# A change to a kernel

A Trainium2 kernel in raw Bass. Each change is traced through the code before it is run; then its result is given, and at the end why.

## The inputs

From the reference program:

~~~python
kernel_name = 'mk_seq_postln_d2_jaxref_r8_1fc8ea'
~~~

The reference program's inputs, by name, type and shape:

~~~text
L0_attn_x: float32 [4, 512, 128]
L0_attn_wq: float32 [16, 64, 128]
L0_attn_wk: float32 [16, 64, 128]
L0_attn_wv: float32 [16, 64, 128]
L0_attn_wo: float32 [128, 1024]
L0_ffn_Wg: float32 [128, 8]
L0_ffn_W1: float32 [8, 128, 256]
L0_ffn_W2: float32 [8, 256, 128]
L1_attn_norm_weight: float32 [128]
L1_attn_Wk: float32 [64, 128]
L1_attn_Wv: float32 [128, 128]
L1_attn_Wq: float32 [64, 128]
L1_attn_eta: float32 [64]
L1_attn_Wout: float32 [128, 128]
L1_ffn_rw1: float32 [128, 128]
L1_ffn_rb1: float32 [128]
L1_ffn_rw2: float32 [128, 8]
L1_ffn_rb2: float32 [8]
L1_ffn_we1: float32 [8, 128, 512]
L1_ffn_be1: float32 [8, 512]
L1_ffn_we2: float32 [8, 512, 128]
L1_ffn_be2: float32 [8, 128]
~~~

## The kernel

This version passes the check below. Parts that the changes do not touch are left out, as marked.

~~~python
import concourse.bass as bass
from concourse import mybir
from contextlib import ExitStack
def seq_postln_kernel(nc, ins, out, scratch):
    f32 = mybir.dt.float32
    u32 = mybir.dt.uint32
    ALU = mybir.AluOpType
    ACT = mybir.ActivationFunctionType
    AX = mybir.AxisListType
    ds = bass.ds
    B, S, D, H, E_DIM = 4, 512, 128, 16, 64
    P = 128
    ST = S // P
    NT = B * ST
    HP = H // 2
    UNITS = 2 * ST
    EX = 8
    F1, F2 = 256, 512
    F = 64
    EPS_LN, EPS_RMS, ETA_MIN = 1e-5, 1e-6, 1e-6
    CH = 16
    NCH = S // CH
    GC = CH + 2
    SC = CH + 4
    RHO_STEP = CH - 4
    START_TAU = 2.0 ** -13
    with ExitStack() as ctx:
        def sb(name, shape, dt=f32, scope=ctx):
            return scope.enter_context(nc.sbuf_tensor(name, shape, dt))
        def sem(name):
            return ctx.enter_context(nc.semaphore(name))
        ident = sb("ident", [P, P])
# ... lines 33 to 52 left out
        hidden = sb("hidden", [P, 2, F2 // P, S])
# ... lines 54 to 69 left out
        with ExitStack() as A:
# ... lines 71 to 77 left out
            ones = sb("ones", [P, F], scope=A)
# ... lines 79 to 92 left out
            means = sb("means", [P, ST, 3], scope=A)
            kg_b = sb("kg_b", [F, NCH, 2, CH], scope=A)
            vT_b = sb("vT_b", [P, S], scope=A)
            kg_all = sb("kg_all", [F, NCH, B, 2 * CH], scope=A)
            vT_all = sb("vT_all", [P, NCH, B, CH], scope=A)
            gram_kg = sb("gram_kg", [2 * CH, S], scope=A)
            gram_v = sb("gram_v", [CH, S], scope=A)
            tA, tG, tV, tVc, tH, tKg, tgg, tvv, tC, tB = (sb(n, [P, CH, CH], scope=A) for n in
                                                          "tA tG tV tVc tH tKg tgg tvv tC tB".split())
            tM = sb("tM", [P, CH, 3], scope=A)
            tZ = sb("tZ", [P, CH, CH, GC], scope=A)
            tmp_z = sb("tmp_z", [P, CH, CH, CH], scope=A)
            tR = sb("tR", [P, 2, CH, CH], scope=A)
            tVC = sb("tVC", [P, 2, CH], scope=A)
            zc = sb("zc", [B, 2, CH, CH, GC], scope=A)
            vc = sb("vc", [B, 2, 2, CH], scope=A)
            a_diag = sb("a_diag", [B * CH, 2, B, CH], scope=A)
            na = sb("na", [B * CH, 2, CH], scope=A)
            gg_rows = sb("gg_rows", [2 * CH, 2, B, F], scope=A)
            vv_rows = sb("vv_rows", [2 * CH, 2, B, D], scope=A)
            mem = sb("mem", [F, B, D], scope=A)
            prods = sb("prods", [P, 4, B, CH], scope=A)
# ... lines 115 to 126 left out
            rho_rep = sb("rho_rep", [F, B], scope=A)
            w_out = sb("w_out", [B, 2, CH], scope=A)
            w_rows = sb("w_rows", [2 * CH, B, F], scope=A)
            memT = sb("memT", [P, B, F], scope=A)
            mw = sb("mw", [F, B, D], scope=A)
        with ExitStack() as A:
            be1T = sb("be1T", [P, EX, F2 // P], scope=A)
# ... lines 134 to 141 left out
        banks = [ctx.enter_context(nc.psum_tensor(f"bank{i}", [P, 512], f32)) for i in range(8)]
# ... lines 143 to 145 left out
        proj_done, proj_kept, scores_done, dve_seen, pool_seen, act_seen, masked_done = map(
            sem, "proj_done proj_kept scores_done dve_seen pool_seen act_seen masked_done".split())
# ... lines 148 to 155 left out
        mem_loaded, kv_done, k_low, k_exped, kv_kept, q_done, q_kept, kv_sent, T_kept, T_staged, gram_done, gram_kept = map(
            sem, "mem_loaded kv_done k_low k_exped kv_kept q_done q_kept kv_sent T_kept T_staged gram_done gram_kept".split())
        tabs_in, tabs_made, tabs_sent, rep_used, qn_done, prods_made, start_done, start_made, state_in = map(
            sem, "tabs_in tabs_made tabs_sent rep_used qn_done prods_made start_done start_made state_in".split())
        y_made, w2_made, w_made, T_made, tau_made, var_now, rho_made, rho_out, rho_kept, mem_scaled = map(
            sem, "y_made w2_made w_made T_made tau_made var_now rho_made rho_out rho_kept mem_scaled".split())
        pe_seen, w_scaled, wT_done, w_rows_made, mem_added, mem_made, mem_set, root_made, pool_steps = map(
            sem, "pe_seen w_scaled wT_done w_rows_made mem_added mem_made mem_set root_made pool_steps".split())
        rep_in = [sem("rep_in0"), sem("rep_in1")]
        memT_done, memT_kept, mw_done, mw_kept, mo_done, mo_kept = map(
            sem, "memT_done memT_kept mw_done mw_kept mo_done mo_kept".split())
        d_loaded, h1_done, h1_kept, gate_b_staged, gateT_done, gateT_kept, be_done, be_kept, stored, rms_var, rms_normed = map(
            sem, "d_loaded h1_done h1_kept gate_b_staged gateT_done gateT_kept be_done be_kept stored rms_var rms_normed".split())
        class Mixture:
            def __init__(self, n, width, func, w1_d, w2_d):
                self.tiles, self.func, self.w1_d, self.w2_d, self.width = width // P, func, w1_d, w2_d, width
                self.got = [sem(f"mix{n}_weights0"), sem(f"mix{n}_weights1")]
                self.h_done, self.h_kept = sem(f"mix{n}_h_done"), sem(f"mix{n}_h_kept")
                self.y_done, self.y_kept = sem(f"mix{n}_y_done"), sem(f"mix{n}_y_kept")
        mix1 = Mixture(1, F1, ACT.Relu, ins["W1"], ins["W2"])
        mix2 = Mixture(2, F2, ACT.Silu, ins["we1"], ins["we2"])
        MIX_UNITS = 2 * B
        FREE = B + 1
        def unit_width(u):
            return P * (u % ST + 1)
        def flat(ap):
            return ap.rearrange("p a d -> p (a d)")
        class Chain:
            def __init__(self, eng, counter):
                self.eng, self.counter, self.base, self.n = eng, counter, 0, 0
            def __call__(self, instruction):
                self.n += 1
                instruction.then_inc(self.counter, 1)
                self.eng.wait_ge(self.counter, self.base + self.n)
        LOADS = 10 * 16
        SENT = 6 * 16
        CHUNK_IN = (5 + 2 * B) * 16
        block = ctx.enter_context(nc.Block())
        @block.sync
        def _(sp):
            for dst, src in ((wq[:, :, :], "wq"), (wk[:, :, :], "wk"), (xT[:, :], "xT"), (ident[:, :], "ident"),
                             (mask[:, :], "mask"), (wvT[:, 0:HP * P], "wvT"), (woT[:, :, :], "woT"),
                             (x_rows[:, :, :], "x_rows"), (wg[:, :], "wg"), (iota8[:, :], "iota8")):
                sp.dma_start(dst, ins[src]).then_inc(loaded, 16)
            def mixture_weights(m):
                with sp.Fori(0, EX // 2) as ep:
                    for slot in range(2):
                        sp.wait_ge(m.y_done, ep * MIX_UNITS + (slot * B + 1))
                        sp.dma_start(w1[:, slot, 0:m.width],
                                     m.w1_d[:, ds(ep * 2 + slot, 1), :].rearrange("p e f -> p (e f)")).then_inc(m.got[slot], 16)
                        sp.dma_start(w2[:, slot, 0:m.tiles, :],
                                     m.w2_d[:, ds(ep * 2 + slot, 1), :, :].rearrange("p e a d -> p (e a) d")).then_inc(m.got[slot], 16)
            sp.sem_inc(mix1.y_done, FREE)
            mixture_weights(mix1)
# ... lines 210 to 233 left out
            with sp.Fori(0, NCH // 2) as cp:
                for half in range(2):
                    sp.wait_ge(rep_used, cp * 2 + (half + 1))
                    c = cp * 2 + half
                    def of_chunk(name):
                        a = scratch[name].rearrange("(b c) z -> c b z", b=B)[ds(c, 1), :, :]
                        return a.rearrange("c b z -> (c b) z")
# ... lines 241 to 247 left out
                    for dst, src in ((gg_rows[0:CH, half, :, :], "g"), (gg_rows[CH:2 * CH, half, :, :], "gm"),
                                     (vv_rows[0:CH, half, :, :], "vt")):
                        steps = scratch[src].rearrange("(b c j) f -> c j b f", b=B, j=CH)[ds(c, 1), :, :, :]
                        sp.dma_start(dst, steps.rearrange("c j b f -> (c j) b f")).then_inc(rep_in[half], 16)
            sp.wait_ge(mo_kept, B)
            for dst, src in ((be1T[:, :, :], "be1T"), (be2[:, :], "be2"), (rw1[:, :], "rw1"), (rw2[:, :], "rw2"),
                             (rb1[:, :], "rb1"), (rb2[:, :], "rb2")):
                sp.dma_start(dst, ins[src]).then_inc(d_loaded, 16)
            sp.sem_inc(mix2.y_done, FREE)
            mixture_weights(mix2)
# ... lines 258 to 261 left out
        def _(pool):
# ... lines 263 to 268 left out
            def norm_sequence(n, b, keep_T):
                pool.wait_ge(var_made, n * B + b + 1)
                pool.tensor_tensor(rstd[:, :], var_eps[:, :], neg_half[:, :], ALU.pow).then_inc(rstd_made, 1)
                pool.wait_ge(rows_normed, n * B + b + 1)
                pool.sem_inc(pool_seen, 1)
                pool.tensor_copy(x_rows[:, ds(b * ST, ST), :], norm_rows[:, :, :]).then_inc(rows_stored, 1)
                if keep_T is not None:
                    pool.wait_ge(seqT_kept, keep_T * B + b + 1)
                    pool.sem_inc(pool_seen, 1)
                    pool.tensor_copy(xT[:, ds(b * S, S)], seqT[:, :]).then_inc(xT_stored, 1)
            for free in (seq_staged, xT_stored, rows_stored, T_staged):
                pool.sem_inc(free, 1)
            with pool.Fori(0, B) as b:
                pool.wait_ge(scores_done, b * (HP * UNITS) + 1)
                pool.sem_inc(pool_seen, 1)
                pool.tensor_copy(xT_b[:, :], xT[:, ds(b * S, S)]).then_inc(seq_staged, 1)
                with pool.Fori(0, HP + 1) as p:
                    pool.wait_ge(proj_done, (b * (HP + 1) + p) * 3 + 1)
                    pool.sem_inc(pool_seen, 1)
                    pool.tensor_copy(flat(qk_pair[:, :, :]), qk_all[:, ds(p * (2 * D), 2 * D)]).then_inc(pair_staged, 1)
                norm_sequence(0, b, 0)
            with pool.Fori(0, B) as b:
                norm_sequence(1, b, None)
                pool.wait_ge(rms_var, b + 1)
                pool.tensor_tensor(rstd[:, :], var_eps[:, :], neg_half[:, :], ALU.pow).then_inc(rstd_made, 1)
                pool.wait_ge(T_kept, b + 1)
                pool.sem_inc(pool_seen, 1)
                pool.tensor_copy(kg_all[:, :, ds(b, 1), :].rearrange("p c b j -> p (c b) j"),
                                 kg_b[:, :, :, :].rearrange("p c a j -> p c (a j)"))
                pool.tensor_copy(vT_all[:, :, ds(b, 1), :].rearrange("p c b j -> p (c b) j"),
                                 vT_b[:, :].rearrange("p (c j) -> p c j", j=CH)).then_inc(T_staged, 1)
            pool.wait_ge(mem_set, 1)
            with pool.Fori(0, NCH // 2) as cp:
                for n in range(2 * CH):
                    t = n % CH
# ... lines 304 to 307 left out
                    pool.sem_inc(pool_seen, 1)
                    pool.tensor_scalar(var_m[:, :], tau2[:, col], -EPS_LN, tau2[:, t + 1:t + 2], ALU.mult, ALU.add).then_inc(pool_steps, 1)
                    pool.wait_ge(pool_steps, at + 1)
                    pool.sem_inc(pool_seen, 1)
                    pool.tensor_scalar(var_e[:, t + 1:t + 2], tau2[:, t + 1:t + 2], EPS_LN, var_m[:, :], ALU.mult, ALU.add).then_inc(var_now, 1)
                    if t == RHO_STEP + 1:
                        pool.wait_ge(rho_kept, cp * 2 + n // CH + 1)
                        pool.tensor_tensor(mem[:, :, :], mem[:, :, :], rho_rep[:, :].unsqueeze(2).to_broadcast([F, B, D]),
                                           ALU.mult).then_inc(mem_scaled, 1)
            pool.wait_ge(rep_used, NCH + 2)
            pool.tensor_tensor(rho[:, 0:1], tau2[:, 0:1], neg_half[0:B, 0:1], ALU.pow).then_inc(root_made, 1)
            with pool.Fori(0, B) as b:
                norm_sequence(2, b, 2)
            with pool.Fori(0, B) as b:
                pool.wait_ge(gate_made, 2)
                pool.wait_ge(gateT_done, b + 1)
                pool.sem_inc(pool_seen, 1)
                pool.tensor_copy(gate_b[:, :, :], gate[:, ds(b * ST, ST), :]).then_inc(gate_b_staged, 1)
            with pool.Fori(0, B) as b:
                norm_sequence(3, b, None)
        @block.tensor
        def _(pe):
            def transpose_rows(src, bank, n, b):
                for st in range(ST):
                    t = pe.transpose(bank[:, st * P:(st + 1) * P], src[:, st, :], ident[:, :])
                t.then_inc(rows_T, 1)
# ... lines 334 to 343 left out
                def queries(p, hh):
                    n = b * (HP + 1) + p
                    if hh == 0:
                        pe.wait_ge(pair_staged, n + 1)
                    pe.wait_ge(proj_kept, n * 3 + (hh + 1))
                    pe.matmul(proj_bank[:, :], qk_pair[:, hh, :], xT_b[:, :], start=True,
                              stop=True).then_inc(proj_done, 1)
                def values(p):
                    pe.wait_ge(proj_kept, (b * (HP + 1) + p) * 3 + 3)
                    for k in range(ST):
                        m = pe.matmul(proj_bank[:, k * P:(k + 1) * P], xT_b[:, k * P:(k + 1) * P],
                                      wvT[:, ds(p * P, P)], start=True, stop=True)
                    m.then_inc(proj_done, 1)
# ... lines 357 to 364 left out
                    def scores(u):
                        hh, qt = divmod(u, ST)
                        if u >= 3:
                            pe.wait_ge(masked_done, it * UNITS + (u - 2))
                        pe.matmul(s_bank[u % 3][:, 0:unit_width(u)], query[:, hh, qt * P:(qt + 1) * P],
                                  xT_b[:, 0:unit_width(u)], start=True, stop=True).then_inc(scores_done, 1)
                    def transposes(u):
                        pe.wait_ge(probs_done, it * UNITS + (u + 1))
                        if u >= 2:
                            pe.wait_ge(probsT_kept, it * UNITS + (u - 1))
                        for k in range(u % ST + 1):
                            t = pe.transpose(t_bank[u % 2][:, k * P:(k + 1) * P], probs[:, u % 3, k * P:(k + 1) * P],
                                             ident[:, :])
                        t.then_inc(transposed, 1)
# ... lines 379 to 408 left out
            def mixture(m):
                H_BANKS = 4
                with pe.Fori(0, EX // 2) as ep:
                    for j in range(MIX_UNITS + 1):
                        slot, nb = divmod(j, B)
                        if j < MIX_UNITS:
                            if nb == 0:
                                pe.wait_ge(m.got[slot], ep * 32 + 32)
                            for ft in range(m.tiles):
                                n = j * m.tiles + ft
                                pe.wait_ge(m.h_kept, ep * (MIX_UNITS * m.tiles) + n + 1)
                                pe.matmul(banks[n % H_BANKS][:, :], w1[:, slot, ft * P:(ft + 1) * P],
                                          xT[:, nb * S:(nb + 1) * S], start=True, stop=True).then_inc(m.h_done, 1)
                        if j >= 1:
                            slot = (j - 1) // B
                            pe.wait_ge(m.h_kept, ep * (MIX_UNITS * m.tiles) + (j * m.tiles + H_BANKS))
                            pe.wait_ge(m.y_kept, ep * MIX_UNITS + j)
                            for st in range(ST):
                                for ft in range(m.tiles):
                                    y = pe.matmul(banks[4 + (j - 1) % 2][:, st * D:(st + 1) * D],
                                                  hidden[:, (j - 1) % 2, ft, st * P:(st + 1) * P], w2[:, slot, ft, :],
                                                  start=(ft == 0), stop=(ft == m.tiles - 1))
                            y.then_inc(m.y_done, 1)
# ... lines 432 to 453 left out
                              start=True, stop=True)
                    m = pe.matmul(banks[1][0:CH, steps], vT_b[:, steps], vT_b[:, steps], start=True, stop=True)
                m.then_inc(gram_done, 1)
            pe.wait_ge(T_staged, B + 1)
            with pe.Fori(0, NCH // 2) as cp:
                for half in range(2):
                    c = cp * 2 + half
                    pe.wait_ge(mem_made, c + 1)
                    for b in range(B):
                        m = pe.matmul(banks[0][:, b * 2 * CH:(b + 1) * 2 * CH], mem[:, b, :],
                                      kg_all[:, ds(c, 1), b, :].rearrange("p c j -> p (c j)"), start=True, stop=True)
                    m.then_inc(qn_done, 1)
                    pe.wait_ge(prods_made, c + 1)
                    pe.matmul(banks[1][0:B * CH, 0:B * CH], prods[:, 0, :, :].rearrange("p b j -> p (b j)"),
                              vT_all[:, ds(c, 1), :, :].rearrange("p c b j -> p (c b j)"), start=True, stop=True)
# ... lines 469 to 474 left out
                    pe.sem_inc(pe_seen, 1)
                    pe.matmul(banks[5][0:B, 0:CH * SC], of_sequence[:, :], spread[:, :, :].rearrange("p u s -> p (u s)"),
                              start=True, stop=True).then_inc(state_in, 1)
                    pe.wait_ge(rho_made, c + 1)
                    pe.sem_inc(pe_seen, 1)
                    pe.matmul(banks[2][0:F, 0:B], ones[0:B, :], rho_diag[:, :], start=True, stop=True).then_inc(rho_out, 1)
                    pe.wait_ge(w_scaled, c + 1)
                    pe.sem_inc(pe_seen, 1)
                    pe.transpose(banks[3][0:2 * CH, 0:B], w_out[:, :, :].rearrange("p a j -> p (a j)"),
                                 ident[0:B, 0:B]).then_inc(wT_done, 1)
                    pe.wait_ge(w_rows_made, c + 1)
                    pe.sem_inc(pe_seen, 1)
                    for b in range(B):
                        m = pe.matmul(banks[4][0:F, b * D:(b + 1) * D], w_rows[:, b, :], vv_rows[:, half, b, :], start=True,
                                      stop=True)
                    m.then_inc(mem_added, 1)
            pe.wait_ge(rho_made, NCH + 1)
            pe.matmul(banks[2][0:F, 0:B], ones[0:B, :], rho_diag[:, :], start=True, stop=True).then_inc(rho_out, 1)
            for b in range(B):
                m = pe.transpose(banks[5][:, b * F:(b + 1) * F], mem[:, b, :], ident[0:F, 0:F])
            m.then_inc(memT_done, 1)
            pe.wait_ge(memT_kept, 1)
# ... lines 497 to 532 left out
        def _(dve):
            link = Chain(dve, chain)
            def norm_sequence(n, b):
                rows = x_rows[:, ds(b * ST, ST), :]
                for st in range(ST):
                    i = dve.bn_stats(bn[:, st, :], x_rows[:, ds(b * ST + st, 1), :].rearrange("p a d -> p (a d)"))
                link(i)
                dve.sem_inc(dve_seen, 1)
                for st in range(ST):
                    i = dve.bn_aggr(mv[:, st, :], bn[:, st, :])
                link(i)
                dve.tensor_scalar(var_eps[:, :], mv[:, :, 1], EPS_LN, None, ALU.add).then_inc(var_made, 1)
                dve.wait_ge(rows_stored, n * B + b + 1)
                dve.wait_ge(rows_T, n * B + b + 1 if n < 3 else 3 * B + 1)
                dve.wait_ge(rstd_made, rstds(n, b))
                for st in range(ST):
                    i = dve.tensor_scalar(norm_rows[:, st, :],
                                          x_rows[:, ds(b * ST + st, 1), :].rearrange("p a d -> p (a d)"), mv[:, st, 0:1],
                                          rstd[:, st:st + 1], ALU.subtract, ALU.mult)
                i.then_inc(rows_normed, 1)
            def rstds(n, b):
                return (b + 1) if n == 0 else (B + 2 * b + 1) if n == 1 else (n + 1) * B + b + 1
# ... lines 555 to 576 left out
            def mixture(m):
                with dve.Fori(0, EX // 2) as ep:
                    for j in range(MIX_UNITS):
                        slot, nb = divmod(j, B)
                        dve.wait_ge(m.y_done, ep * MIX_UNITS + j + FREE + 1)
                        dve.wait_ge(m.y_kept, ep * MIX_UNITS + max(j - 3, 0) + 2)
                        for st in range(ST):
                            i = nb * ST + st
                            y = dve.scalar_tensor_tensor(out=x_rows[:, i, :], in0=banks[4 + j % 2][:, st * D:(st + 1) * D],
                                                         scalar=gate[:, i, ds(ep * 2 + slot, 1)], in1=x_rows[:, i, :],
                                                         op0=ALU.mult, op1=ALU.add)
                        y.then_inc(m.y_kept, 1)
# ... lines 589 to 594 left out
            with dve.Fori(0, B) as b:
                def keep_queries(p):
                    for hh in range(2):
                        dve.wait_ge(proj_done, (b * (HP + 1) + p) * 3 + (hh + 2))
                        dve.tensor_copy(query[:, hh, :], proj_bank[:, :]).then_inc(proj_kept, 1)
                keep_queries(0)
                with dve.Fori(0, HP) as p:
                    it = b * HP + p
                    def mask_max(u):
                        W = unit_width(u)
                        if u >= 2:
                            dve.wait_ge(exp_done, it * UNITS + (u - 1))
                        dve.wait_ge(scores_done, it * UNITS + (u + 2))
                        dve.sem_inc(dve_seen, 1)
                        dve.tensor_tensor_reduce(out=masked[:, u % 2, 0:W], in0=s_bank[u % 3][:, 0:W],
                                                 in1=mask[:, S - W:S], scale=-0.125, scalar=3.0e38, op0=ALU.add,
                                                 op1=ALU.min, accum_out=row_stats[:, u, 0:1]).then_inc(masked_done, 1)
                    def normalise(u):
                        W = unit_width(u)
                        dve.wait_ge(exp_done, it * UNITS + (u + 1))
                        dve.reciprocal(row_stats[:, u, 2:3], row_stats[:, u, 1:2]).then_inc(recip_done, 1)
                        dve.wait_ge(recip_done, it * UNITS + (u + 1))
                        dve.tensor_scalar(probs[:, u % 3, 0:W], probs[:, u % 3, 0:W], row_stats[:, u, 2:3], None,
                                          ALU.mult).then_inc(probs_done, 1)
# ... lines 619 to 628 left out
                    dst = flat(x_rows[:, ds(b * ST, ST), :])
                    dve.tensor_tensor(dst, y_bank[:, :], dst, ALU.add).then_inc(y_kept, 1)
                dve.wait_ge(y_kept, (b + 1) * HP + 1)
                link.base, link.n = b * 2, 0
# ... lines 633 to 638 left out
            mixture(mix1)
            dve.wait_ge(mix1.y_kept, EX * B + 2)
            base = 2 * B + link.n
            for dst, value in ((ones, 1.0), (vv_rows, 1.0), (a_diag, 0.0), (mem, 0.0), (tau, 1.0), (tau2, 1.0), (var_e, EPS_LN)):
                dve.memset(dst[(slice(None),) * len(dst.shape)], value)
            for i, value in enumerate((-2.0, 2.0 / (F * D), -1.0, 1.0)):
                m = dve.memset(col_scale[:, i:i + 1], value)
            m.then_inc(mem_set, 1)
            dve.wait_ge(mem_set, 1)
            link.base, link.n = base, 0
            dve.wait_ge(mem_loaded, 7 * 16)
# ... lines 650 to 655 left out
            with dve.Fori(0, B) as b:
# ... lines 657 to 668 left out
                dve.wait_ge(kv_done, b + 1)
                dve.tensor_scalar(flat(k_exp[:, :, :]), proj_bank[:, 0:ST * F], 0.0, None, ALU.min).then_inc(k_low, 1)
                dve.wait_ge(k_exped, 2 * b + 1)
                dve.wait_ge(kv_sent, b * SENT + 1)
# ... lines 673 to 677 left out
                dve.tensor_scalar(q_exp[:, 1, :], t_bank[1][0:F, :], 0.0, None, ALU.min).then_inc(k_low, 1)
                dve.wait_ge(T_staged, b + 1)
                dve.wait_ge(gram_done, b + 1)
                dve.sem_inc(dve_seen, 1)
# ... lines 682 to 713 left out
            def by_u(ap):
                return ap.unsqueeze(2).to_broadcast([P, CH, CH])
            def by_j(ap):
                return ap.unsqueeze(1).to_broadcast([P, CH, CH])
            def tt(out, a, c, op):
                return dve.tensor_tensor(out, a, c, op)
            def stt(out, a, scalar, c, op0, op1):
                return dve.scalar_tensor_tensor(out=out, in0=a, scalar=scalar, in1=c, op0=op0, op1=op1)
# ... lines 722 to 741 left out
            def diagonal(ap):
                return ap[:, 0:CH * CH:CH + 1]
            dve.tensor_scalar(tVC[:, 0, :], diagonal(flat(tV[:, :, :])), -1.0, None, ALU.mult)
            dve.tensor_scalar(tVC[:, 1, :], diagonal(flat(tB[:, :, :])), 1.0 / (F * D), None, ALU.mult).then_inc(tabs_made, 1)
            CUBE = [P, CH, CH, CH]
            tt(tmp_z[:, :, :, :], tR[:, 0, :, :].rearrange("p u j -> p j u").unsqueeze(3).to_broadcast(CUBE),
# ... lines 748 to 760 left out
            dve.tensor_reduce(out=of_sequence[:, :], in_=both.rearrange("p (b u) -> p b u", b=B), axis=AX.X,
                              op=ALU.add).then_inc(mem_set, 1)
            dve.wait_ge(mem_set, 2)
            dve.wait_ge(T_staged, B + 1)
            PER_HALF = 6 + 5 * (CH - 1) + 1 + 3 + 1
            dve.sem_inc(rep_used, 2)
            dve.sem_inc(mem_made, 1)
            dve.sem_inc(tau_made, 1)
            dve.sem_inc(var_now, 1)
            with dve.Fori(0, NCH // 2) as cp:
                for half in range(2):
                    link.base, link.n = base + cp * (2 * PER_HALF) + half * PER_HALF, 0
                    c = cp * 2 + half
                    n0 = cp * (2 * CH) + half * CH
                    dve.wait_ge(qn_done, c + 1)
                    dve.sem_inc(dve_seen, 1)
                    qh = banks[0][:, 0:B * 2 * CH].rearrange("p (b a j) -> p b a j", a=2, j=CH)
                    v_now = vT_all[:, ds(c, 1), :, :].rearrange("p c b j -> p (c b) j")
                    tt(prods[:, 1, :, :], qh[:, :, 0, :], v_now, ALU.mult)
                    tt(prods[:, 2, :, :], qh[:, :, 1, :], v_now, ALU.mult)
                    link(dve.tensor_copy(prods[:, 0, :, :], qh[:, :, 0, :]))
                    tt(prods[:, 3, :, :], prods[:, 0, :, :], prods[:, 0, :, :], ALU.mult).then_inc(prods_made, 1)
                    dve.wait_ge(rep_in[half], cp * CHUNK_IN + CHUNK_IN)
                    dve.wait_ge(start_done, c + 1)
                    dve.sem_inc(dve_seen, 1)
# ... lines 786 to 790 left out
                    tt(spread[:, :, :], start[:, :].unsqueeze(1).to_broadcast([B * CH, CH, SC]),
                       of_step[:, :].unsqueeze(2).to_broadcast([B * CH, CH, SC]), ALU.mult).then_inc(start_made, 1)
                    dve.wait_ge(state_in, c + 1)
                    dve.sem_inc(dve_seen, 1)
                    link(dve.tensor_copy(state[:, :, :].rearrange("p u s -> p (u s)"), banks[5][0:B, 0:CH * SC]))
                    link(stt(floor[:, 0:1], vc[:, half, 0, 0:1], tau2[:, 0:1], state[:, 0, CH + 2:CH + 3], ALU.mult, ALU.add))
                    for j in range(CH):
# ... lines 798 to 801 left out
                        if j > 0:
                            dve.wait_ge(chain, link.base + link.n)
                        stt(y[:, col], tau[:, col], state[:, j, CH:CH + 1], floor[:, col], ALU.mult, ALU.max).then_inc(y_made, 1)
                        dve.wait_ge(y_made, n + 1)
                        stt(w_sq[:, col], floor[:, col], -1.0, y[:, col], ALU.mult, ALU.add).then_inc(w2_made, 1)
                        dve.wait_ge(w2_made, n + 1)
                        dve.wait_ge(var_now, n + 1)
                        stt(rest[:, col], w_sq[:, col], vc[:, half, 1, col], var_e[:, col], ALU.mult, ALU.add).then_inc(chain, 1)
                        link.n += 1
                        if j < CH - 1:
# ... lines 812 to 833 left out
                        if j == RHO_STEP:
                            dve.wait_ge(chain, link.base + link.n)
                            link(dve.reciprocal(rho[:, 0:1], tau[:, col]))
                            link(dve.tensor_scalar(rho[:, 0:1], rho[:, 0:1], START_TAU, None, ALU.mult))
                            tt(rho[:, 1:2], rho[:, 0:1], rho[:, 0:1], ALU.mult).then_inc(chain, 1)
                            link.n += 1
                            dve.tensor_scalar(rho_diag[:, :], ident[0:B, 0:B], rho[:, 0:1], None, ALU.mult).then_inc(rho_made, 1)
                    dve.wait_ge(T_made, n0 + CH)
                    dve.wait_ge(tau_made, n0 + CH + 1)
                    dve.wait_ge(var_now, n0 + CH + 1)
                    dve.sem_inc(dve_seen, 1)
                    dve.tensor_scalar(tau2[:, 0:1], tau2[:, CH:CH + 1], rho[:, 1:2], None, ALU.mult)
                    dve.tensor_scalar(var_e[:, 0:1], var_e[:, CH:CH + 1], rho[:, 1:2], None, ALU.mult)
                    link(dve.tensor_scalar(tau[:, 0:1], tau[:, CH:CH + 1], rho[:, 0:1], None, ALU.mult))
                    dve.wait_ge(wT_done, c + 1)
                    dve.sem_inc(dve_seen, 1)
                    tt(w_rows[:, :, :], gg_rows[:, half, :, :], banks[3][0:2 * CH, 0:B].unsqueeze(2).to_broadcast([2 * CH, B, F]),
                       ALU.mult).then_inc(w_rows_made, 1)
                    dve.wait_ge(mem_scaled, c + 1)
                    dve.wait_ge(mem_added, c + 1)
                    dve.sem_inc(dve_seen, 1)
                    tt(flat(mem[:, :, :]), flat(mem[:, :, :]), banks[4][0:F, :], ALU.add).then_inc(mem_made, 1)
                    dve.sem_inc(rep_used, 1)
            assert link.n == PER_HALF, link.n
            base = base + NCH * PER_HALF
            link.base, link.n = base, 0
            dve.wait_ge(root_made, 1)
            dve.tensor_scalar(rho_diag[:, :], ident[0:B, 0:B], rho[:, 0:1], None, ALU.mult).then_inc(rho_made, 1)
            dve.wait_ge(memT_done, 1)
            dve.tensor_copy(flat(memT[:, :, :]), banks[5][:, 0:B * F]).then_inc(memT_kept, 1)
            dve.wait_ge(mw_done, 1)
            dve.wait_ge(rho_kept, NCH + 1)
            tt(mw[:, :, :], banks[4][0:F, :].rearrange("p (b d) -> p b d", b=B),
               rho_rep[:, :].unsqueeze(2).to_broadcast([F, B, D]), ALU.mult).then_inc(mw_kept, 1)
            dve.wait_ge(rows_stored, 2 * B + 1)
            for b in range(B):
# ... lines 870 to 897 left out
        def _(act):
            def keep_logits(n, b):
                act.wait_ge(logits_done, n * B + b + 2)
                act.sem_inc(act_seen, 1)
                act.activation(logits[:, ds(b * ST, ST), :], pv_bank[:, 0:ST * EX].rearrange("p (a d) -> p a d", d=EX),
                               ACT.Copy).then_inc(logits_kept, 1)
            act.preload_act_table(ACT.Exp)
            with act.Fori(0, B) as b:
                def keep_values(p):
                    act.wait_ge(proj_done, (b * (HP + 1) + p) * 3 + 4)
                    act.activation(flat(v_pair[:, :, :]), proj_bank[:, :], ACT.Copy).then_inc(proj_kept, 1)
                keep_values(0)
                with act.Fori(0, HP) as p:
                    it = b * HP + p
                    def exps(u):
                        W = unit_width(u)
                        act.wait_ge(masked_done, it * UNITS + (u + 1))
                        act.activation(probs[:, u % 3, 0:W], masked[:, u % 2, 0:W], ACT.Exp, bias=row_stats[:, u, 0:1],
                                       scale=-1.0, accum_out=row_stats[:, u, 1:2]).then_inc(exp_done, 1)
                    def keepT(u):
                        hh, qt = divmod(u, ST)
                        act.wait_ge(transposed, it * UNITS + (u + 1))
                        act.activation(probsT[:, hh, 0:qt + 1, qt * P:(qt + 1) * P],
                                       t_bank[u % 2][:, 0:unit_width(u)].rearrange("p (k q) -> p k q", q=P),
                                       ACT.Copy).then_inc(probsT_kept, 1)
# ... lines 923 to 931 left out
                act.wait_ge(rows_T, b + 2)
                act.activation(seqT[:, :], y_bank[:, :], ACT.Copy).then_inc(seqT_kept, 1)
                keep_logits(0, b)
            act.wait_ge(shifted, 1)
            act.activation(gate[:, :, :], gate[:, :, :], ACT.Exp).then_inc(gate_exp, 1)
            def mixture(m):
                act.preload_act_table(m.func)
                act.sem_inc(m.h_kept, 4)
                with act.Fori(0, EX // 2) as ep:
                    for j in range(MIX_UNITS):
                        slot = j // B
                        for ft in range(m.tiles):
                            n = j * m.tiles + ft
                            if ft == 0:
                                act.wait_ge(m.y_done, ep * MIX_UNITS + max(j + FREE - 1, FREE))
                            act.wait_ge(m.h_done, ep * (MIX_UNITS * m.tiles) + n + 1)
                            if m is mix2:
                                act.sem_inc(act_seen, 1)
                                act.activation(hidden[:, j % 2, ft, :], banks[n % 4][:, :], m.func,
                                               bias=be1T[:, ds(ep * 2 + slot, 1), ft:ft + 1].rearrange("p a d -> p (a d)"))\
                                   .then_inc(m.h_kept, 1)
                            else:
                                act.activation(hidden[:, j % 2, ft, :], banks[n % 4][:, :], m.func).then_inc(m.h_kept, 1)
            mixture(mix1)
            act.wait_ge(mem_loaded, 7 * 16)
            act.preload_act_table(ACT.Exp)
            with act.Fori(0, B) as b:
                act.wait_ge(q_done, b + 1)
                act.wait_ge(rows_T, B + b + 2)
                act.activation(seqT[:, :], y_bank[:, :], ACT.Copy, scale=norm_w[:, 0:1]).then_inc(seqT_kept, 1)
                act.wait_ge(k_low, 2 * b + 1)
                act.activation(k_exp[:, :, :], k_exp[:, :, :], ACT.Exp).then_inc(k_exped, 1)
# ... lines 964 to 966 left out
            with act.Fori(0, NCH // 2) as cp:
                for n in range(2 * CH):
                    half, t = divmod(n, CH)
                    act.wait_ge(y_made, cp * (2 * CH) + n + 1)
                    act.activation(w[:, t:t + 1], floor[:, t:t + 1], ACT.Sqrt, bias=y[:, t:t + 1], scale=-1.0).then_inc(w_made, 1)
                    act.wait_ge(T_made, cp * (2 * CH) + n + 1)
                    act.activation(tau[:, t + 1:t + 2], tau2[:, t + 1:t + 2], ACT.Sqrt).then_inc(tau_made, 1)
                    if t == RHO_STEP + 1:
                        act.wait_ge(rho_out, cp * 2 + half + 1)
                        act.activation(rho_rep[:, :], banks[2][0:F, 0:B], ACT.Copy).then_inc(rho_kept, 1)
            act.wait_ge(rho_out, NCH + 1)
            act.activation(rho_rep[:, :], banks[2][0:F, 0:B], ACT.Copy).then_inc(rho_kept, 1)
            act.preload_act_table(ACT.Silu)
            act.wait_ge(d_loaded, 6 * 16)
            with act.Fori(0, B) as b:
                act.wait_ge(xT_stored, B + b + 1)
                act.wait_ge(logits_done, B + b + 1)
                act.wait_ge(rows_T, 2 * B + b + 2)
                act.activation(seqT[:, :], y_bank[:, :], ACT.Copy).then_inc(seqT_kept, 1)
                act.wait_ge(h1_done, b + 1)
                act.activation(h1T[:, :], proj_bank[:, :], ACT.Silu, bias=rb1[:, 0:1]).then_inc(h1_kept, 1)
# ... lines 988 to 990 left out
            with act.Fori(0, B) as b:
                act.wait_ge(gateT_done, b + 2)
                act.activation(flat(gateT[:, :, :]), proj_bank[0:EX, :], ACT.Copy).then_inc(gateT_kept, 1)
            mixture(mix2)
_OUT = (128, 16, 128)
def kernel(**inputs):
# ... lines 997 to 1001 left out
    P = 128
    x = g["L0_attn_x"].reshape(2048, P)
    laid = {
# ... lines 1005 to 1007 left out
        "iota8": np.tile(np.arange(8, dtype=np.float32), (P, 1)),
# ... lines 1009 to 1022 left out
        "eta": np.tile(g["L1_attn_eta"], (P, 1)),
# ... lines 1024 to 1027 left out
        "rb2": np.tile(g["L1_ffn_rb2"], (P, 1)),
# ... lines 1029 to 1034 left out
    arrays, ins = {}, {}
    for name, a in laid.items():
        a = np.ascontiguousarray(a)
        arrays["in_" + name] = a
        ins[name] = nc.dram_tensor("in_" + name, a.shape, mb.dt.from_np(a.dtype), kind="ExternalInput").ap()
    scratch = {name: nc.dram_tensor("scratch_" + name, shape, mb.dt.float32, kind="Internal").ap()
# ... lines 1041 to 1043 left out
    out = nc.dram_tensor("out_0", (P, 16, P), mb.dt.float32, kind="ExternalOutput").ap()
# ... lines 1045 to 1048 left out
~~~

## The check

Each version is built for the chip and then run in the instruction-level simulator with its race detector on. The run must end, and the outputs must be finite and agree with the reference within bounds. A version can fail by a data race, a semaphore race, a deadlock, NaN or inf, wrong values, a read of memory that it has not written, or a refusal by the build. The simulator fills memory that was never written with NaN and refuses most reads of bytes that still belong to an earlier tile.

## Change 1, to the kernel above

~~~diff
--- before.py
+++ after.py
@@ -22,8 +22,8 @@
     NCH = S // CH
     GC = CH + 2
     SC = CH + 4
-    RHO_STEP = CH - 4
-    START_TAU = 2.0 ** -13
+    RHO_STEP = CH // 2
+    START_TAU = 2.0 ** -20
     with ExitStack() as ctx:
         def sb(name, shape, dt=f32, scope=ctx):
             return scope.enter_context(nc.sbuf_tensor(name, shape, dt))
@@ -93,7 +93,7 @@
             means = sb("means", [P, ST, 3], scope=A)
             kg_b = sb("kg_b", [F, NCH, 2, CH], scope=A)
             vT_b = sb("vT_b", [P, S], scope=A)
-            kg_all = sb("kg_all", [F, NCH, B, 2 * CH], scope=A)
+            kg_all = sb("kg_all", [F, NCH + 1, B, 2 * CH], scope=A)
             vT_all = sb("vT_all", [P, NCH, B, CH], scope=A)
             gram_kg = sb("gram_kg", [2 * CH, S], scope=A)
             gram_v = sb("gram_v", [CH, S], scope=A)
@@ -101,7 +101,7 @@
                                                           "tA tG tV tVc tH tKg tgg tvv tC tB".split())
             tM = sb("tM", [P, CH, 3], scope=A)
             tZ = sb("tZ", [P, CH, CH, GC], scope=A)
-            tmp_z = sb("tmp_z", [P, CH, CH, CH], scope=A)
+            tmp_z = hidden[:, :, :, :].rearrange("p a t s -> p (a t s)").rearrange("p (j u t) -> p j u t", j=CH, u=CH)
             tR = sb("tR", [P, 2, CH, CH], scope=A)
             tVC = sb("tVC", [P, 2, CH], scope=A)
             zc = sb("zc", [B, 2, CH, CH, GC], scope=A)
@@ -127,6 +127,12 @@
             rho_rep = sb("rho_rep", [F, B], scope=A)
             w_out = sb("w_out", [B, 2, CH], scope=A)
             w_rows = sb("w_rows", [2 * CH, B, F], scope=A)
+            ggT = sb("ggT", [F, B, 2 * CH], scope=A)
+            kg_next = sb("kg_next", [F, B, 2 * CH], scope=A)
+            cross = sb("cross", [2 * CH, B, 2 * CH], scope=A)
+            xw = sb("xw", [2 * CH, B, 2 * CH], scope=A)
+            old_qh = sb("old_qh", [P, B, 2 * CH], scope=A)
+            g_mem = sb("g_mem", [P, B, CH], scope=A)
             memT = sb("memT", [P, B, F], scope=A)
             mw = sb("mw", [F, B, D], scope=A)
         with ExitStack() as A:
@@ -162,6 +168,8 @@
         pe_seen, w_scaled, wT_done, w_rows_made, mem_added, mem_made, mem_set, root_made, pool_steps = map(
             sem, "pe_seen w_scaled wT_done w_rows_made mem_added mem_made mem_set root_made pool_steps".split())
         rep_in = [sem("rep_in0"), sem("rep_in1")]
+        ggT_done, ggT_kept, cross_done, cross_kept, old_done, old_kept, xw_made = map(
+            sem, "ggT_done ggT_kept cross_done cross_kept old_done old_kept xw_made".split())
         memT_done, memT_kept, mw_done, mw_kept, mo_done, mo_kept = map(
             sem, "memT_done memT_kept mw_done mw_kept mo_done mo_kept".split())
         d_loaded, h1_done, h1_kept, gate_b_staged, gateT_done, gateT_kept, be_done, be_kept, stored, rms_var, rms_normed = map(
@@ -293,10 +301,11 @@
                 pool.tensor_tensor(rstd[:, :], var_eps[:, :], neg_half[:, :], ALU.pow).then_inc(rstd_made, 1)
                 pool.wait_ge(T_kept, b + 1)
                 pool.sem_inc(pool_seen, 1)
-                pool.tensor_copy(kg_all[:, :, ds(b, 1), :].rearrange("p c b j -> p (c b) j"),
+                pool.tensor_copy(kg_all[:, 0:NCH, ds(b, 1), :].rearrange("p c b j -> p (c b) j"),
                                  kg_b[:, :, :, :].rearrange("p c a j -> p c (a j)"))
                 pool.tensor_copy(vT_all[:, :, ds(b, 1), :].rearrange("p c b j -> p (c b) j"),
                                  vT_b[:, :].rearrange("p (c j) -> p c j", j=CH)).then_inc(T_staged, 1)
+            pool.memset(kg_all[:, NCH:NCH + 1, :, :], 0.0).then_inc(T_staged, 1)
             pool.wait_ge(mem_set, 1)
             with pool.Fori(0, NCH // 2) as cp:
                 for n in range(2 * CH):
@@ -310,11 +319,37 @@
                     pool.wait_ge(pool_steps, at + 1)
                     pool.sem_inc(pool_seen, 1)
                     pool.tensor_scalar(var_e[:, t + 1:t + 2], tau2[:, t + 1:t + 2], EPS_LN, var_m[:, :], ALU.mult, ALU.add).then_inc(var_now, 1)
+                    if t == 1:
+                        pool.wait_ge(mem_added, cp * 2 + half + 1)
+                        pool.tensor_tensor(flat(mem[:, :, :]), flat(mem[:, :, :]), banks[4][0:F, :], ALU.add)\
+                            .then_inc(rep_used, 1)
+                    if t == 3:
+                        pool.wait_ge(ggT_done, cp * 2 + half + 1)
+                        pool.sem_inc(pool_seen, 1)
+                        pool.tensor_copy(kg_next[:, :, :], kg_all[:, ds(cp * 2 + half + 1, 1), :, :].rearrange("p c b j -> p (c b) j"))
+                        pool.tensor_copy(flat(ggT[:, :, :]), banks[7][0:F, 0:B * 2 * CH]).then_inc(ggT_kept, 1)
+                    if t == 6:
+                        pool.wait_ge(cross_done, cp * 2 + half + 1)
+                        pool.sem_inc(pool_seen, 1)
+                        pool.tensor_copy(flat(cross[:, :, :]), banks[7][0:2 * CH, B * 2 * CH:2 * B * 2 * CH])\
+                            .then_inc(cross_kept, 1)
+                    if t == CH - 2:
+                        pool.wait_ge(old_done, cp * 2 + half + 1)
+                        pool.sem_inc(pool_seen, 1)
+                        pool.tensor_copy(flat(old_qh[:, :, :]), banks[6][:, 0:B * 2 * CH]).then_inc(old_kept, 1)
+                    if t == CH - 1:
+                        pool.wait_ge(xw_made, cp * 2 + half + 1)
+                        pool.tensor_tensor(w_rows[:, :, :], gg_rows[:, half, :, :],
+                                           banks[3][0:2 * CH, 0:B].unsqueeze(2).to_broadcast([2 * CH, B, F]),
+                                           ALU.mult).then_inc(w_rows_made, 1)
                     if t == RHO_STEP + 1:
-                        pool.wait_ge(rho_kept, cp * 2 + n // CH + 1)
+                        pool.wait_ge(rep_used, cp * 2 + half + 2)
+                        pool.wait_ge(rho_kept, cp * 2 + half + 1)
                         pool.tensor_tensor(mem[:, :, :], mem[:, :, :], rho_rep[:, :].unsqueeze(2).to_broadcast([F, B, D]),
                                            ALU.mult).then_inc(mem_scaled, 1)
-            pool.wait_ge(rep_used, NCH + 2)
+            pool.wait_ge(mem_added, NCH + 1)
+            pool.wait_ge(mem_scaled, NCH)
+            pool.tensor_tensor(flat(mem[:, :, :]), flat(mem[:, :, :]), banks[4][0:F, :], ALU.add).then_inc(mem_made, 1)
             pool.tensor_tensor(rho[:, 0:1], tau2[:, 0:1], neg_half[0:B, 0:1], ALU.pow).then_inc(root_made, 1)
             with pool.Fori(0, B) as b:
                 norm_sequence(2, b, 2)
@@ -454,15 +489,22 @@
                               start=True, stop=True)
                     m = pe.matmul(banks[1][0:CH, steps], vT_b[:, steps], vT_b[:, steps], start=True, stop=True)
                 m.then_inc(gram_done, 1)
-            pe.wait_ge(T_staged, B + 1)
+            pe.wait_ge(T_staged, B + 2)
+            def from_memory(bank, kg, done):
+                for b in range(B):
+                    m = pe.matmul(bank[:, b * 2 * CH:(b + 1) * 2 * CH], mem[:, b, :], kg[:, b, :], start=True, stop=True)
+                m.then_inc(done, 1)
+            def add_outer(half):
+                for b in range(B):
+                    m = pe.matmul(banks[4][0:F, b * D:(b + 1) * D], w_rows[:, b, :], vv_rows[:, half, b, :], start=True,
+                                  stop=True)
+                m.then_inc(mem_added, 1)
+            pe.wait_ge(mem_set, 2)
+            pe.wait_ge(gram_kept, B)
+            from_memory(banks[0], kg_all[:, 0, :, :], qn_done)
             with pe.Fori(0, NCH // 2) as cp:
                 for half in range(2):
                     c = cp * 2 + half
-                    pe.wait_ge(mem_made, c + 1)
-                    for b in range(B):
-                        m = pe.matmul(banks[0][:, b * 2 * CH:(b + 1) * 2 * CH], mem[:, b, :],
-                                      kg_all[:, ds(c, 1), b, :].rearrange("p c j -> p (c j)"), start=True, stop=True)
-                    m.then_inc(qn_done, 1)
                     pe.wait_ge(prods_made, c + 1)
                     pe.matmul(banks[1][0:B * CH, 0:B * CH], prods[:, 0, :, :].rearrange("p b j -> p (b j)"),
                               vT_all[:, ds(c, 1), :, :].rearrange("p c b j -> p (c b j)"), start=True, stop=True)
@@ -475,21 +517,40 @@
                     pe.sem_inc(pe_seen, 1)
                     pe.matmul(banks[5][0:B, 0:CH * SC], of_sequence[:, :], spread[:, :, :].rearrange("p u s -> p (u s)"),
                               start=True, stop=True).then_inc(state_in, 1)
+                    pe.wait_ge(w_rows_made, c + 1)
+                    pe.sem_inc(pe_seen, 1)
+                    add_outer(1 - half)
+                    for b in range(B):
+                        m = pe.matmul(banks[7][0:F, b * 2 * CH:(b + 1) * 2 * CH], gg_rows[:, half, b, :],
+                                      ident[0:2 * CH, 0:2 * CH], start=True, stop=True)
+                    m.then_inc(ggT_done, 1)
+                    pe.wait_ge(ggT_kept, c + 1)
+                    pe.sem_inc(pe_seen, 1)
+                    for b in range(B):
+                        m = pe.matmul(banks[7][0:2 * CH, (B + b) * 2 * CH:(B + b + 1) * 2 * CH], ggT[:, b, :],
+                                      kg_next[:, b, :], start=True, stop=True)
+                    m.then_inc(cross_done, 1)
                     pe.wait_ge(rho_made, c + 1)
                     pe.sem_inc(pe_seen, 1)
                     pe.matmul(banks[2][0:F, 0:B], ones[0:B, :], rho_diag[:, :], start=True, stop=True).then_inc(rho_out, 1)
+                    pe.wait_ge(mem_scaled, c + 1)
+                    pe.sem_inc(pe_seen, 1)
+                    from_memory(banks[6], kg_next, old_done)
                     pe.wait_ge(w_scaled, c + 1)
                     pe.sem_inc(pe_seen, 1)
                     pe.transpose(banks[3][0:2 * CH, 0:B], w_out[:, :, :].rearrange("p a j -> p (a j)"),
                                  ident[0:B, 0:B]).then_inc(wT_done, 1)
-                    pe.wait_ge(w_rows_made, c + 1)
+                    pe.wait_ge(xw_made, c + 1)
                     pe.sem_inc(pe_seen, 1)
                     for b in range(B):
-                        m = pe.matmul(banks[4][0:F, b * D:(b + 1) * D], w_rows[:, b, :], vv_rows[:, half, b, :], start=True,
+                        m = pe.matmul(banks[0][:, b * 2 * CH:(b + 1) * 2 * CH], vv_rows[:, half, b, :], xw[:, b, :], start=True,
                                       stop=True)
-                    m.then_inc(mem_added, 1)
+                    m.then_inc(qn_done, 1)
+            pe.wait_ge(w_rows_made, NCH + 1)
+            add_outer(1)
             pe.wait_ge(rho_made, NCH + 1)
             pe.matmul(banks[2][0:F, 0:B], ones[0:B, :], rho_diag[:, :], start=True, stop=True).then_inc(rho_out, 1)
+            pe.wait_ge(mem_made, 1)
             for b in range(B):
                 m = pe.transpose(banks[5][:, b * F:(b + 1) * F], mem[:, b, :], ident[0:F, 0:F])
             m.then_inc(memT_done, 1)
@@ -639,7 +700,7 @@
             mixture(mix1)
             dve.wait_ge(mix1.y_kept, EX * B + 2)
             base = 2 * B + link.n
-            for dst, value in ((ones, 1.0), (vv_rows, 1.0), (a_diag, 0.0), (mem, 0.0), (tau, 1.0), (tau2, 1.0), (var_e, EPS_LN)):
+            for dst, value in ((ones, 1.0), (vv_rows, 1.0), (a_diag, 0.0), (mem, 0.0), (old_qh, 0.0), (w_rows, 0.0), (tau, 1.0), (tau2, 1.0), (var_e, EPS_LN)):
                 dve.memset(dst[(slice(None),) * len(dst.shape)], value)
             for i, value in enumerate((-2.0, 2.0 / (F * D), -1.0, 1.0)):
                 m = dve.memset(col_scale[:, i:i + 1], value)
@@ -763,8 +824,8 @@
             dve.wait_ge(mem_set, 2)
             dve.wait_ge(T_staged, B + 1)
             PER_HALF = 6 + 5 * (CH - 1) + 1 + 3 + 1
-            dve.sem_inc(rep_used, 2)
-            dve.sem_inc(mem_made, 1)
+            for free in (rep_used, old_kept, w_rows_made):
+                dve.sem_inc(free, 1)
             dve.sem_inc(tau_made, 1)
             dve.sem_inc(var_now, 1)
             with dve.Fori(0, NCH // 2) as cp:
@@ -776,9 +837,11 @@
                     dve.sem_inc(dve_seen, 1)
                     qh = banks[0][:, 0:B * 2 * CH].rearrange("p (b a j) -> p b a j", a=2, j=CH)
                     v_now = vT_all[:, ds(c, 1), :, :].rearrange("p c b j -> p (c b) j")
-                    tt(prods[:, 1, :, :], qh[:, :, 0, :], v_now, ALU.mult)
-                    tt(prods[:, 2, :, :], qh[:, :, 1, :], v_now, ALU.mult)
-                    link(dve.tensor_copy(prods[:, 0, :, :], qh[:, :, 0, :]))
+                    dve.wait_ge(old_kept, c + 1)
+                    tt(prods[:, 0, :, :], qh[:, :, 0, :], old_qh[:, :, 0:CH], ALU.add)
+                    link(tt(g_mem[:, :, :], qh[:, :, 1, :], old_qh[:, :, CH:2 * CH], ALU.add))
+                    tt(prods[:, 1, :, :], prods[:, 0, :, :], v_now, ALU.mult)
+                    tt(prods[:, 2, :, :], g_mem[:, :, :], v_now, ALU.mult)
                     tt(prods[:, 3, :, :], prods[:, 0, :, :], prods[:, 0, :, :], ALU.mult).then_inc(prods_made, 1)
                     dve.wait_ge(rep_in[half], cp * CHUNK_IN + CHUNK_IN)
                     dve.wait_ge(start_done, c + 1)
@@ -845,15 +908,11 @@
                     dve.tensor_scalar(tau2[:, 0:1], tau2[:, CH:CH + 1], rho[:, 1:2], None, ALU.mult)
                     dve.tensor_scalar(var_e[:, 0:1], var_e[:, CH:CH + 1], rho[:, 1:2], None, ALU.mult)
                     link(dve.tensor_scalar(tau[:, 0:1], tau[:, CH:CH + 1], rho[:, 0:1], None, ALU.mult))
+                    dve.wait_ge(cross_kept, c + 1)
                     dve.wait_ge(wT_done, c + 1)
                     dve.sem_inc(dve_seen, 1)
-                    tt(w_rows[:, :, :], gg_rows[:, half, :, :], banks[3][0:2 * CH, 0:B].unsqueeze(2).to_broadcast([2 * CH, B, F]),
-                       ALU.mult).then_inc(w_rows_made, 1)
-                    dve.wait_ge(mem_scaled, c + 1)
-                    dve.wait_ge(mem_added, c + 1)
-                    dve.sem_inc(dve_seen, 1)
-                    tt(flat(mem[:, :, :]), flat(mem[:, :, :]), banks[4][0:F, :], ALU.add).then_inc(mem_made, 1)
-                    dve.sem_inc(rep_used, 1)
+                    tt(xw[:, :, :], cross[:, :, :], banks[3][0:2 * CH, 0:B].unsqueeze(2).to_broadcast([2 * CH, B, 2 * CH]),
+                       ALU.mult).then_inc(xw_made, 1)
             assert link.n == PER_HALF, link.n
             base = base + NCH * PER_HALF
             link.base, link.n = base, 0
~~~

### Trace

1. The hunks in order.
- Constants: `RHO_STEP` goes from 12 to 8, `START_TAU` from 2^-13 to 2^-20.
- `kg_all` gains a chunk slot (33 rather than 32).
- `tmp_z` becomes a view of `hidden`.
- New SBUF: `ggT`, `kg_next`, `cross`, `xw`, `old_qh`, `g_mem`.
- Seven new semaphores.
- Pool prologue: the copy is limited to `0:NCH`; a memset of slot NCH increments `T_staged`.
- Pool loop: new blocks at t = 1, 3, 6, 14, 15; the scale at t = 9 also waits on `rep_used`. Banks 4, 7, 6, 3 are named. The tail adds bank 4 into `mem`.
- PE: the first `from_memory` moves before the loop; the outer product moves to the next chunk; new matmuls go into banks 7, 6, 0.
- DVE memsets add `old_qh` and `w_rows`; the seeds change.
- DVE head: `prods` is formed from bank 0 plus `old_qh`. DVE tail: `w_rows` and `mem` work are removed, `xw` is added.

2. Space and view. `hidden` is [128, 2, 4, 512] fp32, 4096 elements per partition, 16384 bytes. `tmp_z` is 16·16·16 = 4096 elements, so the rearrangement fits exactly. Growth is 512 for `kg_all`, 5 times 512 for `ggT`, `kg_next`, `cross`, `xw`, `old_qh`, and 256 for `g_mem`, 3328 bytes in all, against 16384 removed. Space shrinks. `hidden` is last read by PE in `mixture(mix1)`, and DVE has passed `dve.wait_ge(mix1.y_kept, EX * B + 2)`, itself incremented after the last `y_done`; mix2 writes it only after the chunk phase. No overlap is visible.

3. Do the DVE chain counts still match? The head had one `link` on `tensor_copy`; it now has one `link` on the `g_mem` addition. The tail keeps its one `link`. The removed lines held no `link`. `PER_HALF` is still 6 + 75 + 1 + 3 + 1 = 86, and its makeup is untouched by the diff. Nothing to report.

4. First trip, could PE and DVE block each other? Seeds give `rep_used`=1, `old_kept`=1, `w_rows_made`=1. PE waits `T_staged` >= B+2 = 6: the seed 1, four staged copies, one memset make 6. PE's `from_memory(banks[0], ...)` gives `qn_done`=1. DVE passes `qn_done` and `old_kept` >= 1 and makes `prods`. PE reaches `w_rows_made` >= 1, met by the seed, and `add_outer(1)` multiplies zeroed `w_rows` by `vv_rows` set to 1.0, so bank 4 is zero and `mem_added`=1. Pool at t=1 would add it and set `rep_used`=2; SP needs 1 for chunk 0 and 2 for chunk 1. The slot that chunk 1's load overwrites is thereby freed after the outer product read it.

5. Same trip, later steps. `ggT_done`=1 leads to Pool at t=3, `ggT_kept`=1, then `cross_done`=1 and Pool at t=6. DVE makes `rho_made` after j=8. ACT at t=9 waits `rho_out` >= 1, giving `rho_kept`=1. Pool at t=9 has already incremented `var_now`, then waits `rep_used` >= 2 and `rho_kept` >= 1, both reachable. `mem_scaled`=1 releases PE's `from_memory(banks[6], kg_next, old_done)`; Pool at t=14 copies and sets `old_kept`=2. At t=15 `var_now` is incremented before `pool.wait_ge(xw_made, ...)`, so DVE's wait for `var_now` >= 17 is met, `xw` is made, and Pool follows. No cycle.

6. Middle and last trips. For c=7, `w_rows_made` needs 8: the seed plus seven, made by Pool at t=15 of chunk 6. For c=31, `kg_next` reads slot 32, written by `pool.memset(kg_all[:, NCH:NCH + 1, :, :], 0.0)`, so the read stays in bounds and written. After the loop PE waits `w_rows_made` >= 33 = 1 + 32, then `mem_added` reaches 33; Pool waits `mem_added` >= 33 and `mem_scaled` >= 32, then gives `mem_made`=1, which PE awaits before the transposes. The counts agree.

7. Does each new operand suit its engine? The matmul outputs: `banks[7][0:F, ...]` spans columns 0 to 127 and the cross product columns 128 to 255, both within 512 fp32 of one bank. Each matmul writes 32 columns of its own with `start=True` and `stop=True`, so nothing accumulates and cleared bits do no damage. `xw` on DVE reads `banks[3]` as its only PSUM input, with `cross` in SBUF. `prods[:, 0]` reads bank 0 as its only PSUM input. These DVE and PE forms are legal.

8. The Pool forms remain. At t=1: `pool.tensor_tensor(flat(mem[:, :, :]), flat(mem[:, :, :]), banks[4][0:F, :], ALU.add)`. `banks` is made by `ctx.enter_context(nc.psum_tensor(f"bank{i}", [P, 512], f32))`, so `banks[4]` is PSUM, and `pool` is GpSimd. Is the access possible through any path? The Trainium skill, page "PSUM — Partial Sum Buffer", says GpSimd has neither a read nor a write port to PSUM, and that a GpSimd operation with a PSUM operand is turned down by the back end's verifier. Every Pool instruction printed in the code before the change names SBUF only; this one does not.

9. How many such lines are there? t=3 copies `banks[7][0:F, 0:B * 2 * CH]` into `ggT`. t=6 copies `banks[7][0:2 * CH, ...]` into `cross`. t=14 copies `banks[6][:, 0:B * 2 * CH]` into `old_qh`. t=15 multiplies by `banks[3][0:2 * CH, 0:B]`. The tail adds `banks[4][0:F, :]` again. Six instructions put a PSUM operand on Pool. None depends on a runtime condition: `t` is a Python integer over `range(2 * CH)`, so all are emitted while the kernel is built.

10. Is `half` bound in the Pool loop? The old line spelled `n // CH`, and four lines after `t = n % CH` are left out. This cannot be settled from the printed lines; an unbound name would also stop the build. `kernel`, partly left out, does not alter the engine of these operands.

11. Weighing. The ordering counts in steps 4 to 6 close, space shrinks, and the new buffers have writers. The Pool operands in PSUM are certain on every schedule and are met before any simulation, ahead of any value question about 2^-20. The forecast is that the build refuses the kernel at a GpSimd instruction with a PSUM operand, first the `banks[4]` addition at t=1.

Verdict before the run: the build refuses it (chance of passing: 3 in 100).

### Result

The version was refused by the build.

~~~text
ValueError: I-486 (InstTensorTensor): ins[1], tensor 'bank4', is in PSUM, which the Pool engine (nc.gpsimd) cannot read or write, and the compiler refuses it. Issue this instruction on nc.vector or nc.scalar, or give it a tensor in SBUF
  line 1104, in kernel: seq_postln_kernel(nc, ins, out, scratch)
  line 269, in seq_postln_kernel: @block.gpsimd
  line 324, in _: pool.tensor_tensor(flat(mem[:, :, :]), flat(mem[:, :, :]), banks[4][0:F, :], ALU.add)\
~~~

## Trying a fix

Steps 8 and 9 found it: the message's `ins[1]` in `bank4` is the t == 1 addition, first of six Pool instructions reading PSUM. All can move to another engine: the three PSUM copies, with the `kg_next` copy sharing `ggT_kept`, fit ACT; `w_rows` and both `mem` additions fit DVE.

~~~diff
--- before.py
+++ after.py
@@ -320,27 +320,4 @@
                     pool.sem_inc(pool_seen, 1)
                     pool.tensor_scalar(var_e[:, t + 1:t + 2], tau2[:, t + 1:t + 2], EPS_LN, var_m[:, :], ALU.mult, ALU.add).then_inc(var_now, 1)
-                    if t == 1:
-                        pool.wait_ge(mem_added, cp * 2 + half + 1)
-                        pool.tensor_tensor(flat(mem[:, :, :]), flat(mem[:, :, :]), banks[4][0:F, :], ALU.add)\
-                            .then_inc(rep_used, 1)
-                    if t == 3:
-                        pool.wait_ge(ggT_done, cp * 2 + half + 1)
-                        pool.sem_inc(pool_seen, 1)
-                        pool.tensor_copy(kg_next[:, :, :], kg_all[:, ds(cp * 2 + half + 1, 1), :, :].rearrange("p c b j -> p (c b) j"))
-                        pool.tensor_copy(flat(ggT[:, :, :]), banks[7][0:F, 0:B * 2 * CH]).then_inc(ggT_kept, 1)
-                    if t == 6:
-                        pool.wait_ge(cross_done, cp * 2 + half + 1)
-                        pool.sem_inc(pool_seen, 1)
-                        pool.tensor_copy(flat(cross[:, :, :]), banks[7][0:2 * CH, B * 2 * CH:2 * B * 2 * CH])\
-                            .then_inc(cross_kept, 1)
-                    if t == CH - 2:
-                        pool.wait_ge(old_done, cp * 2 + half + 1)
-                        pool.sem_inc(pool_seen, 1)
-                        pool.tensor_copy(flat(old_qh[:, :, :]), banks[6][:, 0:B * 2 * CH]).then_inc(old_kept, 1)
-                    if t == CH - 1:
-                        pool.wait_ge(xw_made, cp * 2 + half + 1)
-                        pool.tensor_tensor(w_rows[:, :, :], gg_rows[:, half, :, :],
-                                           banks[3][0:2 * CH, 0:B].unsqueeze(2).to_broadcast([2 * CH, B, F]),
-                                           ALU.mult).then_inc(w_rows_made, 1)
                     if t == RHO_STEP + 1:
                         pool.wait_ge(rep_used, cp * 2 + half + 2)
@@ -348,7 +325,5 @@
                         pool.tensor_tensor(mem[:, :, :], mem[:, :, :], rho_rep[:, :].unsqueeze(2).to_broadcast([F, B, D]),
                                            ALU.mult).then_inc(mem_scaled, 1)
-            pool.wait_ge(mem_added, NCH + 1)
-            pool.wait_ge(mem_scaled, NCH)
-            pool.tensor_tensor(flat(mem[:, :, :]), flat(mem[:, :, :]), banks[4][0:F, :], ALU.add).then_inc(mem_made, 1)
+            pool.wait_ge(mem_made, 1)
             pool.tensor_tensor(rho[:, 0:1], tau2[:, 0:1], neg_half[0:B, 0:1], ALU.pow).then_inc(root_made, 1)
             with pool.Fori(0, B) as b:
@@ -902,4 +877,7 @@
                             link.n += 1
                             dve.tensor_scalar(rho_diag[:, :], ident[0:B, 0:B], rho[:, 0:1], None, ALU.mult).then_inc(rho_made, 1)
+                            dve.wait_ge(mem_added, c + 1)
+                            dve.sem_inc(dve_seen, 1)
+                            tt(flat(mem[:, :, :]), flat(mem[:, :, :]), banks[4][0:F, :], ALU.add).then_inc(rep_used, 1)
                     dve.wait_ge(T_made, n0 + CH)
                     dve.wait_ge(tau_made, n0 + CH + 1)
@@ -914,7 +892,12 @@
                     tt(xw[:, :, :], cross[:, :, :], banks[3][0:2 * CH, 0:B].unsqueeze(2).to_broadcast([2 * CH, B, 2 * CH]),
                        ALU.mult).then_inc(xw_made, 1)
+                    tt(w_rows[:, :, :], gg_rows[:, half, :, :], banks[3][0:2 * CH, 0:B].unsqueeze(2).to_broadcast([2 * CH, B, F]),
+                       ALU.mult).then_inc(w_rows_made, 1)
             assert link.n == PER_HALF, link.n
             base = base + NCH * PER_HALF
             link.base, link.n = base, 0
+            dve.wait_ge(mem_added, NCH + 1)
+            dve.sem_inc(dve_seen, 1)
+            tt(flat(mem[:, :, :]), flat(mem[:, :, :]), banks[4][0:F, :], ALU.add).then_inc(mem_made, 1)
             dve.wait_ge(root_made, 1)
             dve.tensor_scalar(rho_diag[:, :], ident[0:B, 0:B], rho[:, 0:1], None, ALU.mult).then_inc(rho_made, 1)
@@ -1031,4 +1014,19 @@
                     act.wait_ge(T_made, cp * (2 * CH) + n + 1)
                     act.activation(tau[:, t + 1:t + 2], tau2[:, t + 1:t + 2], ACT.Sqrt).then_inc(tau_made, 1)
+                    if t == 3:
+                        act.wait_ge(ggT_done, cp * 2 + half + 1)
+                        act.sem_inc(act_seen, 1)
+                        act.activation(kg_next[:, :, :], kg_all[:, ds(cp * 2 + half + 1, 1), :, :].rearrange("p c b j -> p (c b) j"),
+                                       ACT.Copy)
+                        act.activation(flat(ggT[:, :, :]), banks[7][0:F, 0:B * 2 * CH], ACT.Copy).then_inc(ggT_kept, 1)
+                    if t == 6:
+                        act.wait_ge(cross_done, cp * 2 + half + 1)
+                        act.sem_inc(act_seen, 1)
+                        act.activation(flat(cross[:, :, :]), banks[7][0:2 * CH, B * 2 * CH:2 * B * 2 * CH],
+                                       ACT.Copy).then_inc(cross_kept, 1)
+                    if t == CH - 2:
+                        act.wait_ge(old_done, cp * 2 + half + 1)
+                        act.sem_inc(act_seen, 1)
+                        act.activation(flat(old_qh[:, :, :]), banks[6][:, 0:B * 2 * CH], ACT.Copy).then_inc(old_kept, 1)
                     if t == RHO_STEP + 1:
                         act.wait_ge(rho_out, cp * 2 + half + 1)
~~~

No Pool line keeps a PSUM operand. The added DVE instructions leave `chain` and `PER_HALF` = 86 alone; `rep_used`, `w_rows_made` and `mem_made` keep their counts. DVE at j = 8 needs only the previous chunk's `w_rows`, so no wait cycle appears. ACT precedes every reader through the same semaphores. Remaining risks are races against left-out lines, bank use there, and values under 2^-20, all hidden by the refusal. Chance of passing: 77 in 100.

The patched version passed the check.

The run confirms that no Pool access to PSUM remains and that the moved work is ordered; the patched version was not run on a chip. It cures the fault. It puts the `w_rows` multiply and the `mem` additions back on DVE, while Pool keeps the `mem` scaling; another repair would let ACT copy the operands in banks 3 and 4 to SBUF for Pool. No hunk ran alone. "six Pool instructions" are six source lines, eleven instructions. Beside the previous chunk's `w_rows`, the `mem_added` wait at j = 8 needs PE to have passed the `state_in` matmul, which DVE has awaited before the loop over `j`, so this adds no cycle.

## Why change 1 failed

The rule that decides is that Pool has no path to PSUM, for reads or writes; it comes from the Trainium skill's PSUM page, and the build enforces it whatever the semaphores do. Before the change DVE, which may read PSUM, did the `w_rows` multiply and the `mem` addition. The staging copies did not exist.

On a chip. The build refuses this version, so no program exists and nothing reaches a chip.

The trace in hindsight. The forecast was right, and step 8 decided it. Step 9's six is right as a count of source lines, five in the loop and one after it, but not of instructions: `for n in range(2 * CH)` with `t = n % CH` meets each value of `t` twice, so a full build would emit ten in the loop and one after it, eleven in all. Step 10 left open, on left-out lines, whether `half` is bound in the Pool loop. The result settles this, since `pool.wait_ge(mem_added, cp * 2 + half + 1)` is evaluated just before the refused instruction and raised nothing. The growth of 3328 bytes, `PER_HALF` of 86 and the final count of 33 recompute correctly. The ordering in steps 4 to 6 was not run in this version. The patched version passed with `START_TAU` of 2^-20 and `RHO_STEP` of 8, so those values meet the bounds there, and its order is partly other than that of steps 4 to 6.

To carry over. When a change moves copies or arithmetic from the Vector engine to Pool, or gives Pool new ones, trace every operand back to its allocation: any slice of a `psum_tensor` is refused there, however sound the semaphore order is.
